# A change to a kernel

A Trainium2 kernel in raw Bass. Each change is traced through the code before it is run; then its result is given, and at the end why.

## The inputs

From the reference program:

~~~python
kernel_name = 'mk_gnn_resnorm_d1_gnn_r32_3bf533'
~~~

The reference program's inputs, by name, type and shape:

~~~text
x: float32 [3125, 128]
src: int32 [100000]
dst: int32 [100000]
edge_type_8: int32 [100000]
node_type_8: int32 [3125]
L0_gnn_Wk: float32 [2, 8, 128, 128]
L0_gnn_Wq: float32 [2, 8, 128, 128]
L0_gnn_Wv: float32 [2, 8, 128, 128]
L0_gnn_Wa: float32 [2, 8, 128, 128]
L0_gnn_pri: float32 [2, 8, 8]
L0_gnn_Watt: float32 [2, 8, 8, 16, 16]
L0_gnn_Wmsg: float32 [2, 8, 8, 16, 16]
L0_gnn_skip: float32 [2, 8]
L0_gnn_ln_g: float32 [2, 128]
L0_gnn_ln_b: float32 [2, 128]
L0_gnn_Wff: float32 [128, 128]
L0_gnn_bff: float32 [128]
~~~

## The kernel

This version passes the check below. Parts that the changes do not touch are left out, as marked.

~~~python
from contextlib import ExitStack, contextmanager
import numpy as np
import concourse.bass as bass
from concourse import mybir
F32 = mybir.dt.float32
BF16 = mybir.dt.bfloat16
I32 = mybir.dt.int32
ALU = mybir.AluOpType
ACT = mybir.ActivationFunctionType
AX = mybir.AxisListType
ds = bass.ds
P = 128
NODES, HID = 3125, 128
EDGES = 100000
HEADS, HS = 8, 16
TYPES, RELS, LAYERS = 8, 8, 2
EPS = 1e-5
NP = 125
NT = NODES // NP
BT = 5
NBATCH = NT // BT
BN = BT * NP
KEY_CUT = 3 * NP
EP = 125
EC = EDGES // EP
EB = 4
BLOCKS = EDGES // EB
ROW_TILES = 4
GR = ROW_TILES * P
GROUPS = -(-(BLOCKS + NODES) // GR)
ROWS = GROUPS * GR
TILES = ROWS // P
SLOTS = ROW_TILES * EB
RC = ROWS // P
HALF = TILES // 2
# ... lines 36 to 45 stand in the diff
FLOOR = -1e29
RESET = -1e31
class Steps:
    def __init__(self, engine, sem):
        self.engine, self.sem, self.count, self.steps = engine, sem, 0, 0
    def step(self, instruction):
        instruction.then_inc(self.sem, 1)
        self.count = self.count + 1
        self.steps += 1
    def wait(self):
        self.engine.wait_ge(self.sem, self.count)
    def chained(self, instruction):
        self.step(instruction)
        self.wait()
    @contextmanager
    def loop(self, trips, steps_each):
        start, steps = self.count, self.steps
# ... lines 63 to 66 left out
        self.count = start + trips * steps_each
START, DMA_START = 1, 16
class Arena:
    def __init__(self, whole):
        self.whole, self.used = whole, 0
    def take(self, shape, dt=F32, rows=P):
        count = int(np.prod(shape))
        words = -(-count * (2 if dt == BF16 else 4) // 64) * 16
        ap = self.whole[0:rows, self.used:self.used + words]
        self.used += words
        if dt != F32:
            ap = ap.bitcast(dt)
        ap = ap[:, 0:count]
        if len(shape) > 1:
            names = "abcd"[:len(shape)]
            ap = ap.rearrange(f"p ({' '.join(names)}) -> p {' '.join(names)}", **dict(zip(names, shape)))
        return ap
def build(nc, x, src, dst, etype, ntype, Wk, Wq, Wv, Wa, pri, Watt, Wmsg, skip, ln_g, ln_b, Wff, bff, out):
    ctx = ExitStack()
    with ctx:
        def sb(name, shape, dt=F32):
            return ctx.enter_context(nc.sbuf_tensor(name, shape, dt))
        def sem(name):
            return ctx.enter_context(nc.semaphore(name))
# ... lines 91 to 97 stand in the diff
        row_node_int = dram("row_node_int", [ROWS], I32)
        query_table = dram("query_table", [NODES + P, HID])
        line_table = dram("line_table", [NODES * RELS, LINE])
        row_table = dram("row_table", [ROWS, OUT_LINE])
# ... lines 102 to 114 stand in the diff
        alpha_part = sb("alpha_part", [NP, NT])
        alpha = sb("alpha", [NP, NT])
        type_col = sb("type_col", [NP, NT], I32)
        type_col_f = sb("type_col_f", [NP, NT])
        skip_sig = sb("skip_sig", [P, TYPES])
        weights = sb("weights", [P, TYPES, 4, HID])
# ... lines 121 to 126 left out
        info = sb("info", [NP, NT, 4], I32)
        block_of = sb("block_of", [P, TILES], I32)
        node_of = sb("node_of", [P, TILES])
        tile_base = sb("tile_base", [P, TILES])
        codes = sb("codes", [P, TILES * EB], I32)
        limit = sb("limit", [P, TILES * EB])
        first_nodes = sb("first_nodes", [1, TILES], I32)
# ... lines 134 to 137 left out
        lines = sb("lines", [P, 2, SLOTS, LINE])
        scratch = sb("scratch", [P, 1600])
        area = sb("area", [P, 12288])
        lines_arena = Arena(lines[:, :, :, :].rearrange("p a b c -> p (a b c)"))
        scratch_arena = Arena(scratch[:, :])
        area_arena = Arena(area[:, :])
# ... lines 144 to 160 stand in the diff
        held = lines_arena.take([2, RC])
        row_out = lines_arena.take([3, RC])
        node_int = lines_arena.take([RC], I32)
        last_col = lines_arena.take([2])
        last_row = lines_arena.take([P + 1], F32, 2)
        prior_row = lines_arena.take([P], F32, 2)
        prior_col = lines_arena.take([2])
        tile_rows = lines_arena.take([2, 2, P], F32, HALF)
        base_row = lines_arena.take([TILES], F32, 1)
        block_idx = [lines_arena.take([PART], I32) for _ in range(2)]
        block_in = [lines_arena.take([PART, 2 * EB], I32) for _ in range(2)]
        slot_ok = [lines_arena.take([PART, EB]) for _ in range(2)]
        last_idx = sb("last_idx", [NP, BT], I32)
        table_rows = [area_arena.take([RELS, LINE], F32, NP) for _ in range(BT)]
        query_out = area_arena.take([BT, HID], F32, NP)
        area_arena.used = 0
        last_rows = area_arena.take([BT, OUT_LINE], F32, NP)
# ... lines 178 to 185 left out
        head_t = area_arena.take([BN])
        area_arena.used = 0
        slot_idx = [sb(f"slot_idx{u}", [P, SLOTS], I32) for u in range(2)]
        window = [area_arena.take([ROW_TILES, HID]) for _ in range(2)]
        row_info = [area_arena.take([2, GR]) for _ in range(2)]
        spread = area_arena.take([ROW_TILES, P])
        score = [area_arena.take([ROW_TILES, EB, HEADS]) for _ in range(2)]
        row_max = [area_arena.take([ROW_TILES, HEADS]) for _ in range(2)]
        row_den = [area_arena.take([ROW_TILES, HEADS]) for _ in range(2)]
        prob = [area_arena.take([ROW_TILES, EB, HEADS]) for _ in range(2)]
        max_wide = area_arena.take([ROW_TILES, HEADS, HS])
        den_wide = area_arena.take([ROW_TILES, HEADS, HS])
        run_max = [area_arena.take([GR + 1]) for _ in range(2)]
        factor = area_arena.take([2, GR])
        scaled = area_arena.take([2, GR])
        run_sum = [area_arena.take([2, GR]) for _ in range(2)]
        out_rows = [sb(f"out_rows{u}", [P, ROW_TILES, OUT_LINE]) for u in range(2)]
# ... lines 203 to 209 stand in the diff
        s_emb_in = sem("emb_in")
        s_dve = sem("vector_steps")
# ... lines 212 to 220 stand in the diff
        s_info_dram = sem("node_info_out")
        s_info_in = sem("node_info_in")
        s_zeros = sem("zeros_ready")
        s_zero_out = sem("markers_zeroed")
        s_marks_out = sem("markers_out")
        s_marks_in = sem("markers_in")
        s_idx_vec = sem("index_vector")
# ... lines 228 to 233 left out
        s_blk_used = [sem(f"blocks_used{u}") for u in range(2)]
        s_rel = sem("relation_matrices_ready")
        s_et = sem("embedding_transposed")
        s_etc = sem("embedding_copied")
        s_mask = sem("masked_ready")
# ... lines 239 to 241 left out
        s_q = sem("queries_ready")
        s_qc = sem("queries_copied")
        s_q_out = sem("queries_out")
        s_tk = sem("key_lines_ready")
        s_tv = sem("value_lines_ready")
        s_tkc = sem("key_lines_copied")
        s_tvc = sem("value_lines_copied")
# ... lines 249 to 255 left out
        s_rq = sem("row_queries_ready")
        s_prod = sem("products_ready")
# ... lines 258 to 267 left out
        s_half_used = [sem(f"values_summed{k}") for k in range(2)]
        s_mt = sem("maximum_transposed")
        s_ut = sem("row_totals_transposed")
        s_run = sem("running_maximum_ready")
        s_grow = sem("growth_started")
        s_fac_in = sem("factor_exponents_ready")
        s_fac = sem("factors_ready")
        s_scaled = sem("totals_scaled")
        s_sums = sem("running_sums_ready")
        s_back = sem("rows_transposed_back")
        s_row = sem("rows_copied")
# ... lines 279 to 281 left out
        s_ag = sem("aggregates_ready")
        s_at = sem("aggregates_transposed")
        s_atc = sem("aggregates_copied")
        s_am = sem("masked_aggregates_ready")
        s_y = sem("outputs_ready")
        s_yu = sem("outputs_used")
        s_hu = sem("head_used")
# ... lines 289 to 292 left out
        s_emb = sem("embedding_ready")
        s_skip = sem("skip_exponentials_ready")
        s_gain = sem("gain_applied")
        s_ht = sem("head_transposed")
        s_htc = sem("head_copied")
        s_hy = sem("head_ready")
        s_xa = sem("input_again")
        s_var2 = sem("final_variance_ready")
# ... lines 301 to 307 stand in the diff
        def part_uses(u):
# ... lines 309 to 320 stand in the diff
                         (type_col[:, :], ntype.rearrange("(t p) -> p t", p=NP)),
                         (wff[:, :], Wff), (bff_row[:, :], bff.partition_broadcast(P))):
                with nc.allow_non_contiguous_dma("types of the nodes"):
                    sp.dma_start(t, a).then_inc(s_small_in, 16)
            def node_weights(l):
                for k, w in enumerate((Wk, Wv, Wq)):
                    sp.dma_start(weights[:, :, k, :], w[l].rearrange("t i o -> i t o")).then_inc(s_weights_in, 16)
                sp.wait_ge(s_rel, 1)
                for h in range(HEADS):
                    part = slice(h * HS, (h + 1) * HS)
                    for k, w in enumerate((Watt, Wmsg)):
                        sp.dma_start(rel_mats[part, k, :, part], w[l, h].rearrange("r i o -> i r o")).then_inc(s_weights_in, 16)
                    sp.dma_start(pri_scale[part, :], pri[l, h].partition_broadcast(HS)).then_inc(s_weights_in, 16)
            def output_weights(l):
                if l > 0:
                    sp.wait_ge(s_emb, START + NBATCH * l)
# ... lines 337 to 341 left out
            output_weights(0)
            sp.wait_ge(s_zeros, 1)
            sp.dma_start(query_table[NODES:NODES + P, :], zeros[:, :]).then_inc(s_pad_out, 16)
            sp.wait_ge(s_blocks_ready, 2)
            sp.dma_start(block_lines.rearrange("(p b) c -> p b c", p=EP), blk).then_inc(s_blocks_out, 16)
# ... lines 347 to 356 stand in the diff
            sp.dma_start(row_node.rearrange("k (p r) -> p k r", p=P), row_out[:, 0:2, :]).then_inc(s_rows_out, 16)
            sp.dma_start(row_block.rearrange("(p r) -> p r", p=P), row_out[:, 2, :]).then_inc(s_rows_out, 16)
            sp.dma_start(row_node_int.rearrange("(p r) -> p r", p=P), node_int).then_inc(s_rows_out, 16)
            sp.wait_ge(s_rows_out, 48)
            sp.dma_start(tile_rows[:, 0, :, :], row_node[0].rearrange("(k q p) -> q k p", k=2, p=P)).then_inc(s_rows_in, 16)
            sp.dma_start(tile_rows[:, 1, :, :], row_block.rearrange("(k q p) -> q k p", k=2, p=P)).then_inc(s_rows_in, 16)
            with nc.allow_non_contiguous_dma("first rows of the tiles"):
                sp.dma_start(base_row, row_node[0:1, :].rearrange("o (t p) -> o t p", p=P)[:, :, 0]).then_inc(s_rows_in, 16)
                sp.dma_start(first_nodes[:, :], row_node_int.rearrange("(o t p) -> o t p", o=1, p=P)[:, :, 0]).then_inc(s_rows_in, 16)
            def node_stores(l):
                with sp.Fori(0, NBATCH) as b:
                    for j in range(BT):
                        sp.wait_ge(s_tkc, START + (l * NBATCH + b) * BT + (j + 1))
                        sp.wait_ge(s_tvc, START + (l * NBATCH + b) * BT + (j + 1))
                        sp.dma_start(line_table.rearrange("(t p r) c -> t p (r c)", p=NP, r=RELS)[ds(b * BT + j, 1)].rearrange("o p c -> p (o c)"),
                                     table_rows[j].rearrange("p r c -> p (r c)")).then_inc(s_t_out[j], 16)
                    sp.wait_ge(s_qc, START + l * NBATCH + b + 1)
                    sp.dma_start(query_table[0:NODES, :].rearrange("(t p) d -> p t d", p=NP)[:, ds(b * BT, BT), :],
                                 query_out).then_inc(s_q_out, 16)
            def edge_loads(l, g, half, u, first):
                if not first:
                    sp.wait_ge(s_prod, START + l * GROUPS + g - 1)
                sp.dma_start(slot_idx[u][:, :], codes[:, ds(g * SLOTS, SLOTS)]).then_inc(s_idx_in[u], 16)
                if not first:
                    sp.wait_ge(s_rq, START + l * GROUPS + g - 1)
                    sp.wait_ge(s_fac_in, START + l * GROUPS + g - 1)
                for t in range(ROW_TILES):
                    node = sp.value_load(first_nodes[0:1, ds(g * ROW_TILES + t, 1)], min_val=0, max_val=NODES - 1)
                    sp.dma_start(window[u][:, t, :], query_table[ds(node, P), :]).then_inc(s_win_in[u], 16)
                sp.dma_start(row_info[u], row_node.rearrange("k (g r) -> g k r", r=GR)[ds(g, 1)].rearrange("o k r -> (o k) r").partition_broadcast(P)).then_inc(s_ri_in[u], 16)
            for l in range(LAYERS):
# ... lines 388 to 392 left out
                if l == 0:
                    sp.wait_ge(s_rows_in, 16 * BLK_LOADS)
                    for u in range(2):
                        sp.wait_ge(s_blk_used[u], START + NBATCH)
# ... lines 397 to 401 left out
                with sp.Fori(0, PAIRS) as i:
                    edge_loads(l, 1 + 2 * i, i, 1, False)
                    edge_loads(l, 2 + 2 * i, i + 1, 0, False)
            with sp.Fori(0, NBATCH) as b:
                sp.wait_ge(s_res, START + b)
                sp.wait_ge(s_lr_in, 16 * BT * (NBATCH * (LAYERS - 1) + b + 1))
                sp.dma_start(x_again, x.rearrange("(t p) d -> p t d", p=NP)[:, ds(b * BT, BT), :]).then_inc(s_xa, 16)
                sp.wait_ge(s_res, START + b + 1)
                sp.dma_start(out.rearrange("(t p) d -> p t d", p=NP)[:, ds(b * BT, BT), :], result).then_inc(s_out, 16)
            sp.wait_ge(s_out, DMA_START + 16 * NBATCH)
        @block.gpsimd
        def _(pool):
            own = Steps(pool, s_pool)
            def turn_counted():
                pool.sem_inc(s_turns, 1)
# ... lines 417 to 442 stand in the diff
                for u in range(2):
                    pool.wait_ge(s_blk_used[u], START + b)
                    pool.tensor_copy(block_idx[u], block_of[:, ds((2 * b + u) * PART, PART)]).then_inc(s_blk_idx[u], 1)
                    pool.wait_ge(s_blk_idx[u], b + 1)
                    turn_counted()
                    for t in range(PART):
                        pool.indirect_dma_start(out=block_in[u][:, t, :], out_offset=None, in_=block_lines,
                                                in_offset=bass.IndirectOffsetOnAxis(ap=block_idx[u][:, t:t + 1], axis=0)
                                                ).then_inc(s_blk_in[u], 16)
            def gathers(l, g, half, u, first):
                pool.wait_ge(s_idx_in[u], 16 * (l * part_uses(u) + half + 1))
                for k in range(SLOTS):
                    if k in (0, SLOTS // 2):
                        if not first:
                            pool.wait_ge(s_half_used[k * 2 // SLOTS], START + l * GROUPS + g - 1)
                        turn_counted()
                    pool.indirect_dma_start(out=lines[:, u, k, :], out_offset=None, in_=line_table,
                                            in_offset=bass.IndirectOffsetOnAxis(ap=slot_idx[u][:, k:k + 1], axis=0)
                                            ).then_inc(s_kv_in[u], 16)
            for l in range(LAYERS):
                for j in range(BT):
                    pool.wait_ge(s_t_out[j], DMA_START + 16 * NBATCH * (l + 1))
                gathers(l, 0, 0, 0, True)
                with pool.Fori(0, PAIRS) as i:
                    gathers(l, 1 + 2 * i, i, 1, False)
                    gathers(l, 2 + 2 * i, i + 1, 0, False)
                for u in range(2):
                    pool.wait_ge(s_row_out[u], DMA_START + 16 * (l + 1) * part_uses(u))
                with pool.Fori(0, NBATCH) as b:
                    pool.wait_ge(s_ag, START + l * NBATCH + b)
                    pool.tensor_copy(last_idx[:, :], info[:, ds(b * BT, BT), 3]).then_inc(s_li, 1)
                    pool.wait_ge(s_li, l * NBATCH + b + 1)
                    turn_counted()
                    for j in range(BT):
                        pool.indirect_dma_start(out=last_rows[:, j, :], out_offset=None, in_=row_table,
                                                in_offset=bass.IndirectOffsetOnAxis(ap=last_idx[:, j:j + 1], axis=0)
                                                ).then_inc(s_lr_in, 16)
        @block.tensor
        def _(pe):
            def bank(k, rows, a, b):
                return ps[0:rows, k, a:b]
# ... lines 484 to 512 stand in the diff
                mm.then_inc(ready, 1)
            def node_stage(l):
                pe.wait_ge(s_rel, l + 2)
                pe.wait_ge(s_weights_in, 16 * NODE_LOADS * (l + 1))
                if l == 0:
                    pe.wait_ge(s_block_of, 3)
                def batch_transposed(b):
                    n = l * NBATCH + b
                    pe.wait_ge(s_etc, START + n)
                    pe.wait_ge(s_cur, n + 1)
                    transposed(current, s_et)
                def turn(b, more):
                    n = l * NBATCH + b
                    pe.wait_ge(s_mask, START + n + 1)
                    pe.wait_ge(s_tkc, START + n * BT)
                    pe.wait_ge(s_tvc, START + n * BT)
                    for k in range(2):
                        for part, (lo, hi) in enumerate(((0, KEY_CUT), (KEY_CUT, BN))):
                            for t in range(TYPES):
                                mm = pe.matmul(bank(2 + 2 * k + part, P, 0, hi - lo), weights[:, t, k, :], masked[:, t, lo:hi],
                                               start=(t == 0), stop=(t == TYPES - 1))
                        mm.then_inc(s_kt, 1)
                    pe.wait_ge(s_qc, START + n)
                    for j in range(BT):
                        for t in range(TYPES):
                            mm = pe.matmul(wide(6, NP, j * HID, (j + 1) * HID), masked[:, t, j * NP:(j + 1) * NP], weights[:, t, 2, :],
                                           start=(t == 0), stop=(t == TYPES - 1))
                    mm.then_inc(s_q, 1)
# ... lines 541 to 543 left out
                    for j in range(BT):
                        for k, (ready, copied) in enumerate(((s_tk, s_tkc), (s_tv, s_tvc))):
                            pe.wait_ge(copied, START + n * BT + j)
                            for half in range(2):
                                mm = pe.matmul(bank(2 + 2 * k + half, NP, 0, 512), kv_t[:, k, j * NP:(j + 1) * NP],
                                               rel_mats[:, k, half * 4:half * 4 + 4, :].rearrange("p r d -> p (r d)"), start=True, stop=True)
                            mm.then_inc(ready, 1)
# ... lines 551 to 554 left out
            def row_queries(l, g, half, u):
                pe.wait_ge(s_win_in[u], 16 * ROW_TILES * (l * part_uses(u) + half + 1))
                pe.wait_ge(s_spread, l * GROUPS + g + 1)
                pe.wait_ge(s_prod, START + l * GROUPS + g)
                for t in range(ROW_TILES):
                    mm = pe.matmul(bank(0, P, t * P, (t + 1) * P), spread[:, t, :], window[u][:, t, :], start=True, stop=True)
                mm.then_inc(s_rq, 1)
            def transposes(l, g, u, first):
                G = l * GROUPS + g
                pe.wait_ge(s_maxw, G + 1)
                if not first:
                    pe.wait_ge(s_fac_in, START + G)
                for t in range(ROW_TILES):
                    mm = pe.transpose(bank(5, P, t * P, (t + 1) * P), max_wide[:, t, :, :].rearrange("p h c -> p (h c)"), ident[:, :])
                mm.then_inc(s_mt, 1)
                if not first:
                    pe.wait_ge(s_scaled, START + G - 1)
                for half in range(2):
                    pe.wait_ge(s_pv, 2 * G + half + 1)
                    for t in range(half * ROW_TILES // 2, (half + 1) * ROW_TILES // 2):
                        for k in range(EB):
                            mm = pe.matmul(bank(1 + 2 * u, P, t * P, (t + 1) * P), lines[:, u, t * EB + k, HID:LINE], ident[:, :],
                                           start=(k == 0), stop=(k == EB - 1))
                    mm.then_inc(s_half_used[half], 1)
                pe.wait_ge(s_denw, G + 1)
                for t in range(ROW_TILES):
                    mm = pe.transpose(bank(2 + 2 * u, P, t * P, (t + 1) * P), den_wide[:, t, :, :].rearrange("p h c -> p (h c)"), ident[:, :])
                mm.then_inc(s_ut, 1)
            def back(l, g, u, first):
                G = l * GROUPS + g
                pe.wait_ge(s_sums, START + 2 * G + 2)
                if not first:
                    pe.wait_ge(s_row, START + G)
                for t in range(ROW_TILES):
                    pe.transpose(bank(6, P, t * P, (t + 1) * P), run_sum[u][:, 0, t * P:(t + 1) * P], ident[:, :])
                for t in range(ROW_TILES):
                    mm = pe.matmul(bank(7, P, t * HEADS, (t + 1) * HEADS), run_sum[u][:, 1, t * P:(t + 1) * P], head_pick[:, :], start=True, stop=True)
                mm.then_inc(s_back, 1)
            def edge_stage(l):
                pe.wait_ge(s_tkc, START + NT * (l + 1))
# ... lines 595 to 610 left out
            def output_stage(l):
# ... lines 612 to 619 left out
                def outputs(b):
# ... lines 621 to 623 left out
                    for j in range(BT):
                        for t in range(TYPES):
                            mm = pe.matmul(wide(2, NP, j * HID, (j + 1) * HID), masked[:, t, j * NP:(j + 1) * NP], weights[:, t, 3, :],
                                           start=(t == 0), stop=(t == TYPES - 1))
                    mm.then_inc(s_y, 1)
                def head_transposed(b):
                    pe.wait_ge(s_emb, START + l * NBATCH + b + 1)
                    pe.wait_ge(s_htc, START + b)
                    for j in range(BT):
                        mm = pe.transpose(wide(6, P, j * P, j * P + NP), current[:, j, :], ident[0:NP, 0:NP])
                    mm.then_inc(s_ht, 1)
                def head(b):
                    pe.wait_ge(s_htc, START + b + 1)
                    pe.wait_ge(s_hu, START + b)
                    for j in range(BT):
                        mm = pe.matmul(wide(4, NP, j * HID, (j + 1) * HID), head_t[:, j * NP:(j + 1) * NP], wff[:, :], start=True, stop=True)
# ... lines 640 to 665 left out
        def _(act):
# ... lines 667 to 720 left out
            def sums_widened(l, g, u, first):
                G = l * GROUPS + g
                act.wait_ge(s_den, G + 1)
                if not first:
                    act.wait_ge(s_ut, START + G)
                act.activation(den_wide, row_den[u].unsqueeze(3).broadcast_to([P, ROW_TILES, HEADS, HS]), copy).then_inc(s_denw, 1)
            def rows_stored(l, g, half, u):
                G = l * GROUPS + g
                act.wait_ge(s_back, START + G + 1)
                act.wait_ge(s_row_out[u], DMA_START + 16 * (l * part_uses(u) + half))
                act.activation(out_rows[u][:, :, 0:HID], ps[:, 6, :].rearrange("p (t d) -> p t d", t=ROW_TILES), copy)
                act.activation(out_rows[u][:, :, HID:OUT_LINE],
                               ps[:, 7, 0:ROW_TILES * HEADS].rearrange("p (t d) -> p t d", t=ROW_TILES), copy).then_inc(s_row, 1)
                act.wait_ge(s_row, START + G + 1)
# ... lines 735 to 755 left out
            def output_stage(l):
# ... lines 757 to 759 left out
                def aggregates(b):
                    n = l * NBATCH + b
                    act.wait_ge(s_at, START + n + 1)
                    act.wait_ge(s_am, START + n)
                    copied_wide(emb_t[:, :].rearrange("p (t c) -> p t c", t=BT), 0, P, NP, s_atc)
                def gates(b):
                    n = l * NBATCH + b
                    act.wait_ge(s_y, n + 1)
                    act.wait_ge(s_yu, START + n)
                    act.activation(gate, ps[0:NP, 2:4, :].rearrange("p a c -> p (a c)")[:, 0:BT * HID].rearrange("p (t c) -> p t c", t=BT),
                                   ACT.Sigmoid).then_inc(s_ye, 1)
                def head_copied(b):
                    act.wait_ge(s_ht, b + 1)
                    act.wait_ge(s_hy, START + b)
# ... lines 774 to 790 left out
                with act.Fori(0, NBATCH - 3) as b:
# ... lines 792 to 801 left out
        @block.vector
        def _(dve):
            own = Steps(dve, s_dve)
            chained = own.chained
            def blocks4(ap):
# ... lines 807 to 818 stand in the diff
            dve.wait_ge(s_small_in, 64)
# ... lines 820 to 859 stand in the diff
                own.step(dve.tensor_tensor_scan(held[:, k, :], mark[:, k, :], mark[:, k, :], 0.0, ALU.max, ALU.max))
            own.wait()
# ... lines 862 to 868 stand in the diff
            for k in range(2):
                own.step(dve.tensor_scalar(held[:, k, :], held[:, k, :], prior_col[:, k:k + 1], None, ALU.max))
            own.wait()
            dve.tensor_scalar(row_out[:, 0, :], held[:, 0, :], -1.0, None, ALU.add).then_inc(s_rows_ready, 1)
            dve.tensor_scalar(row_out[:, 1, :], mark[:, 0, :], 0.0, RESET, ALU.is_gt, ALU.mult).then_inc(s_rows_ready, 1)
            chained(dve.tensor_tensor(row_out[:, 2, :], row_iota[:, :], held[:, 1, :], ALU.subtract))
            dve.tensor_scalar(row_out[:, 2, :], row_out[:, 2, :], float(BLOCKS - 1), None, ALU.min).then_inc(s_rows_ready, 1)
            dve.tensor_copy(node_int, row_out[:, 0, :]).then_inc(s_rows_ready, 1)
            dve.wait_ge(s_pe_idx, 6)
            dve.tensor_copy(block_of[:, :], ps[:, 5, 0:TILES]).then_inc(s_block_of, 1)
            dve.tensor_copy(node_of[:, :], ps[:, 4, 0:TILES]).then_inc(s_block_of, 1)
            dve.tensor_scalar(tile_base[:, :], ps[:, 6, 0:TILES], part_index[:, 0:1], None, ALU.add).then_inc(s_block_of, 1)
            dve.wait_ge(s_block_of, 3)
            def masks(b, types=range(TYPES)):
                for t in types:
                    ins = dve.scalar_tensor_tensor(out=masked[:, t, :], in0=type_row[:, ds(b * BN, BN)], scalar=float(t),
                                                   in1=emb_t[:, :], op0=ALU.is_equal, op1=ALU.mult)
                return ins
            def slot_part(b, u):
# ... lines 888 to 890 left out
                dve.wait_ge(s_blk_used[u], START + b)
                dve.tensor_copy(codes[:, slots].rearrange("p (t k) -> p t k", k=EB), block_in[u][:, :, 0:EB])
                chained(dve.tensor_tensor(slot_ok[u], block_in[u][:, :, EB:2 * EB], node_of[:, tiles].unsqueeze(2).broadcast_to([P, PART, EB]), ALU.is_equal))
                dve.tensor_scalar(limit[:, slots], slot_ok[u].rearrange("p t k -> p (t k)"), 2 * OFF, -OFF, ALU.mult, ALU.add).then_inc(s_blk_used[u], 1)
            def node_stage(l):
                dve.wait_ge(s_weights_in, 16 * NODE_LOADS * (l + 1))
                chained(dve.tensor_scalar(pri_scale[:, :], pri_scale[:, :], float(HS) ** -0.5, None, ALU.mult))
                dve.tensor_tensor(rel_mats[:, 0, :, :], rel_mats[:, 0, :, :],
                                  pri_scale[:, :].unsqueeze(2).broadcast_to([P, RELS, HID]), ALU.mult).then_inc(s_rel, 1)
                def turn(b, more):
                    n = l * NBATCH + b
                    if more:
                        dve.wait_ge(s_etc, START + n + 2)
                        dve.wait_ge(s_q, START + n + 1)
                    for j in range(BT):
                        if more and 2 * j < TYPES:
                            ins = masks(b + 1, (2 * j, 2 * j + 1))
                            if 2 * j + 2 == TYPES:
                                ins.then_inc(s_mask, 1)
                        dve.wait_ge(s_tv, START + n * BT + j + 1)
                        dve.wait_ge(s_t_out[j], DMA_START + 16 * n)
                        dve.tensor_copy(table_rows[j][:, :, HID:LINE], ps[0:NP, 4:6, :].rearrange("p a (r d) -> p (a r) d", d=HID)).then_inc(s_tvc, 1)
# ... lines 913 to 915 left out
                dve.wait_ge(s_etc, START + l * NBATCH + 1)
                dve.wait_ge(s_q, START + l * NBATCH)
                masks(0).then_inc(s_mask, 1)
# ... lines 919 to 921 left out
            def spreads(l, g, half, u):
                G = l * GROUPS + g
                dve.wait_ge(s_ri_in[u], 16 * (l * part_uses(u) + half + 1))
                dve.wait_ge(s_rq, START + G)
                for t in range(ROW_TILES):
                    ins = dve.tensor_scalar(spread[:, t, :], row_info[u][:, 0, t * P:(t + 1) * P],
                                            tile_base[:, ds(g * ROW_TILES + t, 1)], None, ALU.is_equal)
                ins.then_inc(s_spread, 1)
            def scores(l, g, half, u):
# ... lines 931 to 933 left out
                dve.wait_ge(s_rq, START + G + 1)
                dve.tensor_tensor(keys.rearrange("p (t k) d -> p t k d", k=EB), keys.rearrange("p (t k) d -> p t k d", k=EB),
                                  ps[:, 0, :].rearrange("p (t d) -> p t d", d=HID).unsqueeze(2).broadcast_to([P, ROW_TILES, EB, HID]),
                                  ALU.mult).then_inc(s_prod, 1)
                dve.wait_ge(s_prod, START + G + 1)
                flat = score[u].rearrange("p t k h -> p (t k) h")
                dve.tensor_reduce(flat, keys.rearrange("p s (h c) -> p s h c", c=HS), AX.X, ALU.add).then_inc(s_sum, 1)
# ... lines 941 to 944 left out
                dve.tensor_reduce(row_max[u], score[u].rearrange("p t k h -> p t h k"), AX.X, ALU.max).then_inc(s_mx, 1)
# ... lines 946 to 948 left out
                dve.tensor_tensor(score[u], score[u], row_max[u].unsqueeze(2).broadcast_to([P, ROW_TILES, EB, HEADS]),
                                  ALU.subtract).then_inc(s_diff, 1)
# ... lines 951 to 968 left out
            def weighted(l, g, u):
# ... lines 970 to 972 left out
                for half in range(2):
                    part = slice(half * SLOTS // 2, (half + 1) * SLOTS // 2)
                    values = lines[:, u, part, HID:LINE].rearrange("p s (h c) -> p s h c", c=HS)
# ... lines 976 to 1023 left out
            def output_stage(l):
# ... lines 1025 to 1030 left out
                def aggregates(b):
# ... lines 1032 to 1036 left out
                    for j in range(BT):
                        ins = dve.tensor_tensor(agg[:, j, :].rearrange("p (h c) -> p h c", c=HS), last_rows[:, j, 0:HID].rearrange("p (h c) -> p h c", c=HS),
# ... lines 1039 to 1112 left out
~~~

## The check

Each version is built for the chip and then run in the instruction-level simulator with its race detector on. The run must end, and the outputs must be finite and agree with the reference within bounds. A version can fail by a data race, a semaphore race, a deadlock, NaN or inf, wrong values, a read of memory that it has not written, or a refusal by the build. The simulator fills memory that was never written with NaN and refuses most reads of bytes that still belong to an earlier tile. The race detector takes semaphore waits and drains, with what follows from them, as order. Queue order serves between TensorE's matmuls and transposes, except in the row-tile case below; on another engine it does not order a compute instruction's write after an earlier compute instruction's read, whatever the distance. It also counts as data races, when nothing orders them, two engines on one PSUM bank and 32-partition quadrant, reads included; two matmuls from different row tiles of one tiling mode into one bank and quadrant; and two Pool instructions in which different Q7 cores both read or both write the same 16 partitions, the cores being counted from each operand's start partition. A wait on an engine's compute instruction covers its earlier compute instructions. Most reads of SBUF or PSUM bytes last written under another tensor's name are refused, padding included.

## Change 1, to the kernel above

~~~diff
--- before.py
+++ after.py
@@ -36,10 +36,11 @@
 PAIRS = (GROUPS - 1) // 2
 assert GROUPS % 2 == 1 and TILES % (2 * NBATCH) == 0
 PART = TILES // (2 * NBATCH)
-LO = 64
-HI = -(-NODES // LO)
-CHUNK = 50
-CHUNK_PAIRS = EC // CHUNK // 2
+CHUNK = 32
+CHUNKS = EDGES // CHUNK
+SAMPLES = EC // CHUNK
+ST = -(-NODES // P)
+assert EC % CHUNK == 0 and SAMPLES <= P
 LINE = 2 * HID
 OUT_LINE = HID + HEADS
 OFF = 1e30
@@ -91,7 +92,7 @@
         def dram(name, shape, dt=F32):
             return nc.dram_tensor(name, shape, dt, kind="Internal").ap()
         block_lines = dram("block_lines", [BLOCKS, 2 * EB], I32)
-        node_info = dram("node_info", [HI * LO, 4], I32)
+        node_info = dram("node_info", [ST * P, 4], I32)
         markers = dram("markers", [ROWS, 2], I32)
         row_node = dram("row_node", [2, ROWS])
         row_block = dram("row_block", [ROWS])
@@ -102,13 +103,16 @@
         ident = sb("ident", [P, P])
         zeros = sb("zeros", [P, P])
         primer = sb("primer", [1, BT + 4, 16])
-        before = sb("before", [HI, HI])
+        before = sb("before", [P, P])
+        next_one = sb("next_one", [P, P])
+        wrap_one = sb("wrap_one", [P, P])
+        ones = sb("ones", [P, P])
         head_pick = sb("head_pick", [P, HEADS])
         part_index = sb("part_index", [P, 1])
-        ones_row = sb("ones_row", [1, P])
-        iota_hi = sb("iota_hi", [P, HI], BF16)
-        iota_lo = sb("iota_lo", [P, LO], BF16)
-        node_iota = sb("node_iota", [HI, LO])
+        ones_bf = sb("ones_bf", [P, P], BF16)
+        iota_hi = sb("iota_hi", [P, ST], BF16)
+        iota_lo = sb("iota_lo", [P, P], BF16)
+        node_iota = sb("node_iota", [P, ST])
         row_iota = sb("row_iota", [P, RC])
         emb = sb("emb", [NP, NT, HID])
         type_row = sb("type_row", [P, NODES])
@@ -144,17 +148,20 @@
         dst_i = lines_arena.take([EC], I32, EP)
         src_i = lines_arena.take([EC], I32, EP)
         ety_i = lines_arena.take([EC], I32, EP)
-        dst_hi_i = scratch_arena.take([EC], I32, EP)
         blk = lines_arena.take([EC // EB, 2 * EB], I32, EP)
-        onehot_lo = [lines_arena.take([CHUNK, LO], BF16, EP) for _ in range(2)]
-        dst_hi = scratch_arena.take([EC], BF16, EP)
-        dst_lo = scratch_arena.take([EC], BF16, EP)
-        onehot_hi = [area_arena.take([CHUNK, HI], BF16, EP) for _ in range(2)]
+        digits_i = scratch_arena.take([2, SAMPLES], I32, EP)
+        digits = scratch_arena.take([2, SAMPLES], BF16, EP)
+        hi_here = scratch_arena.take([SAMPLES, ST], BF16, EP)
+        hi_above = scratch_arena.take([SAMPLES, ST], BF16, EP)
+        lo_above = area_arena.take([SAMPLES, P], BF16, EP)
+        chunk_dst = area_arena.take([ST, CHUNK], I32)
+        starts_later = area_arena.take([ST, CHUNK])
         area_arena.used = 0
-        counts = sb("counts", [HI, 10, LO])
-        counts_int = sb("counts_int", [HI, 3, LO], I32)
-        info_pack = sb("info_pack", [HI, LO, 4], I32)
-        tot = sb("tot", [HI, 2])
+        counts = sb("counts", [P, 10, ST])
+        counts_int = sb("counts_int", [P, 2, ST], I32)
+        start_of = sb("start_of", [P, ST + 1])
+        chunk_i = sb("chunk_i", [P, ST], I32)
+        info_pack = sb("info_pack", [P, ST, 4], I32)
         lines_arena.used = 0
         mark_i = lines_arena.take([RC, 2], I32)
         mark = lines_arena.take([2, RC])
@@ -203,7 +210,8 @@
         ps = ctx.enter_context(nc.psum_tensor("ps", [P, 8, 512], F32))
         s_const = sem("const_ready")
         s_turns = sem("gather_turns")
-        s_edges_in = sem("edges_in")
+        s_dst_in = sem("destinations_in")
+        s_edges_in = sem("sources_and_relations_in")
         s_weights_in = sem("weights_in")
         s_small_in = sem("small_in")
         s_late_in = sem("output_weights_in")
@@ -212,9 +220,9 @@
         s_act = sem("scalar_steps")
         s_pool = sem("pool_steps")
         s_pe_idx = sem("index_products")
-        s_dst_split = sem("destinations_split")
-        s_hot = [sem(f"onehots_ready{u}") for u in range(2)]
-        s_hist = [sem(f"histogram_chunk{u}") for u in range(2)]
+        s_hot = sem("sample_onehots_ready")
+        s_chunk = sem("chunk_indices_ready")
+        s_chunk_in = sem("chunks_in")
         s_blocks_ready = sem("block_lines_ready")
         s_blocks_out = sem("block_lines_out")
         s_info_ready = sem("node_info_ready")
@@ -301,7 +309,7 @@
         s_sd2 = sem("final_deviation_ready")
         s_res = sem("result_ready")
         s_out = sem("result_out")
-        N_CONST = 10
+        N_CONST = 12
         BLK_LOADS = 4
         NODE_LOADS = 3 + 3 * HEADS
         block = ctx.enter_context(nc.Block())
@@ -309,12 +317,12 @@
             return PAIRS + 1 if u == 0 else PAIRS
         @block.sync
         def _(sp):
-            for s in (*s_half_used, *s_hist, *s_blk_used, s_etc, s_tkc, s_tvc, s_qc, s_mask, s_tk, s_tv, s_et, s_q, s_rq, s_fac_in, s_ut, s_scaled, s_back, s_row, s_res, s_ag, s_emb, s_sums, s_prod, s_mt, s_at, s_atc, s_am, s_yu, s_hu, s_htc, s_hy):
+            for s in (*s_half_used, *s_blk_used, s_etc, s_tkc, s_tvc, s_qc, s_mask, s_tk, s_tv, s_et, s_q, s_rq, s_fac_in, s_ut, s_scaled, s_back, s_row, s_res, s_ag, s_emb, s_sums, s_prod, s_mt, s_at, s_atc, s_am, s_yu, s_hu, s_htc, s_hy):
                 sp.sem_inc(s, START)
+            for t, a, done in ((dst_i, dst, s_dst_in), (src_i, src, s_edges_in), (ety_i, etype, s_edges_in)):
+                sp.dma_start(t, a.rearrange("(p c) -> p c", p=EP)).then_inc(done, 16)
             for k, s in enumerate((*s_t_out, s_q_out, *s_row_out, s_out)):
                 sp.dma_start(primer[:, k, :], x[0:1, 0:16]).then_inc(s, DMA_START)
-            for t, a in ((dst_i, dst), (src_i, src), (ety_i, etype)):
-                sp.dma_start(t, a.rearrange("(p c) -> p c", p=EP)).then_inc(s_edges_in, 16)
             sp.dma_start(emb[:, :, :], x.rearrange("(t p) d -> p t d", p=NP)).then_inc(s_emb_in, 16)
             type_int = masked[:, :, :].rearrange("p a b -> p (a b)")[:, 0:NODES].bitcast(I32)
             for t, a in ((type_int, ntype.partition_broadcast(P)),
@@ -347,10 +355,10 @@
             sp.dma_start(markers.rearrange("(p k r) c -> p k (r c)", p=P, k=4),
                          zeros[:, 0:RC // 2].bitcast(I32).unsqueeze(1).broadcast_to([P, 4, RC // 2])).then_inc(s_zero_out, 16)
             sp.wait_ge(s_info_ready, 4)
-            sp.dma_start(node_info.rearrange("(p c) k -> p c k", p=HI), info_pack[:, :, :]).then_inc(s_info_dram, 16)
+            sp.dma_start(node_info.rearrange("(t p) k -> p t k", p=P), info_pack[:, :, :]).then_inc(s_info_dram, 16)
             sp.wait_ge(s_info_dram, 16)
             sp.dma_start(info[:, :, :], node_info[0:NODES, :].rearrange("(t p) k -> p t k", p=NP)).then_inc(s_info_in, 16)
-            sp.wait_ge(s_marks_out, 16 * NT)
+            sp.wait_ge(s_marks_out, 16 * ST)
             sp.wait_ge(s_blocks_out, 16)
             sp.dma_start(mark_i, markers.rearrange("(p r) c -> p r c", p=P)).then_inc(s_marks_in, 16)
             sp.wait_ge(s_rows_ready, 4)
@@ -417,26 +425,34 @@
             def const(instruction):
                 instruction.then_inc(s_const, 1)
             pool.iota(ident[:, :], [[1, P]], base=0, channel_multiplier=-1, allow_small_or_imprecise_dtypes=True).then_inc(s_pool, 1)
-            pool.iota(before[:, :], [[1, HI]], base=0, channel_multiplier=-1, allow_small_or_imprecise_dtypes=True).then_inc(s_pool, 1)
+            pool.iota(before[:, :], [[1, P]], base=0, channel_multiplier=-1, allow_small_or_imprecise_dtypes=True).then_inc(s_pool, 1)
             pool.memset(head_pick[:, :], 0.0).then_inc(s_pool, 1)
             own.count = 3
             own.wait()
-            const(pool.iota(iota_hi[:, :], [[1, HI]], base=0, channel_multiplier=0, allow_small_or_imprecise_dtypes=True))
-            const(pool.iota(iota_lo[:, :], [[1, LO]], base=0, channel_multiplier=0, allow_small_or_imprecise_dtypes=True))
+            const(pool.tensor_scalar(next_one[:, :], before[:, :], -1.0, None, ALU.is_equal))
+            const(pool.tensor_scalar(wrap_one[:, :], before[:, :], float(P - 1), None, ALU.is_equal))
+            pool.wait_ge(s_const, 2)
+            const(pool.iota(iota_hi[:, :], [[1, ST]], base=0, channel_multiplier=0, allow_small_or_imprecise_dtypes=True))
+            const(pool.iota(iota_lo[:, :], [[1, P]], base=0, channel_multiplier=0, allow_small_or_imprecise_dtypes=True))
             const(pool.tensor_scalar(ident[:, :], ident[:, :], 0.0, None, ALU.is_equal))
             const(pool.tensor_scalar(before[:, :], before[:, :], 0.0, None, ALU.is_gt))
             const(pool.affine_select(out=head_pick[:, :], in_=head_pick[:, :], compare_op=ALU.not_equal, fill=1.0,
                                      base=0, pattern=[[-HS, HEADS]], channel_multiplier=1))
             const(pool.iota(part_index[:, :], [[0, 1]], base=0, channel_multiplier=1, allow_small_or_imprecise_dtypes=True))
-            const(pool.memset(ones_row[:, :], 1.0))
-            const(pool.iota(node_iota[:, :], [[1, LO]], base=1, channel_multiplier=LO, allow_small_or_imprecise_dtypes=True))
+            const(pool.memset(ones[:, :], 1.0))
+            const(pool.memset(ones_bf[:, :], 1.0))
+            const(pool.iota(node_iota[:, :], [[P, ST]], base=0, channel_multiplier=1, allow_small_or_imprecise_dtypes=True))
             const(pool.iota(row_iota[:, :], [[1, RC]], base=0, channel_multiplier=RC, allow_small_or_imprecise_dtypes=True))
-            const(pool.memset(tot[:, :], 0.0))
-            pool.wait_ge(s_info_in, 16)
+            pool.wait_ge(s_chunk, 1)
+            for t in range(ST):
+                pool.indirect_dma_start(out=chunk_dst[:, t, :], out_offset=None, in_=dst.rearrange("(c e) -> c e", e=CHUNK),
+                                        in_offset=bass.IndirectOffsetOnAxis(ap=chunk_i[:, t:t + 1], axis=0)).then_inc(s_chunk_in, 16)
+            pool.wait_ge(s_info_ready, 4)
             pool.wait_ge(s_zero_out, 16)
-            for t in range(NT):
-                pool.indirect_dma_start(out=markers, out_offset=bass.IndirectOffsetOnAxis(ap=info[:, t, 0:1], axis=0),
-                                        in_=info[:, t, 1:3], in_offset=None).then_inc(s_marks_out, 16)
+            for t in range(ST):
+                n = min(P, NODES - t * P)
+                pool.indirect_dma_start(out=markers, out_offset=bass.IndirectOffsetOnAxis(ap=info_pack[0:n, t, 0:1], axis=0),
+                                        in_=info_pack[0:n, t, 1:3], in_offset=None).then_inc(s_marks_out, 16)
             pool.wait_ge(s_blocks_out, 16)
             pool.wait_ge(s_block_of, 2)
             with pool.Fori(0, NBATCH) as b:
@@ -484,29 +500,26 @@
             def wide(k, rows, a, b):
                 return bank(k + a // 512, rows, a % 512, (b - 1) % 512 + 1)
             pe.wait_ge(s_const, N_CONST)
-            pe.wait_ge(s_zeros, 1)
-            onehot_zero = zeros[0:EP, :].bitcast(BF16)
-            pe.matmul(bank(0, HI, 0, LO), onehot_zero[:, 0:HI], onehot_zero[:, 0:LO], start=True, stop=False, skip_group_check=True)
-            with pe.Fori(0, CHUNK_PAIRS) as i:
-                for u in range(2):
-                    pe.wait_ge(s_hot[u], i + 1)
-                    for c in range(CHUNK):
-                        mm = pe.matmul(bank(0, HI, 0, LO), onehot_hi[u][:, c, :], onehot_lo[u][:, c, :],
-                                       start=False, stop=False, skip_group_check=True)
-                    mm.then_inc(s_hist[u], 1)
-            pe.matmul(bank(0, HI, 0, LO), onehot_zero[:, 0:HI], onehot_zero[:, 0:LO], start=False, stop=True, skip_group_check=True).then_inc(s_pe_idx, 1)
-            for k in range(2):
-                pe.wait_ge(s_idx_vec, k + 1)
-                pe.matmul(bank(1, HI, k, k + 1), before[:, :], tot[:, k:k + 1], start=True, stop=True).then_inc(s_pe_idx, 1)
+            pe.wait_ge(s_hot, 1)
+            for j in range(SAMPLES):
+                pe.matmul(bank(0, P, 0, ST), ones_bf[0:EP, :], hi_above[:, j, :], start=(j == 0), stop=False)
+                mm = pe.matmul(bank(0, P, 0, ST), lo_above[:, j, :], hi_here[:, j, :], start=False, stop=(j == SAMPLES - 1))
+            mm.then_inc(s_pe_idx, 1)
+            pe.wait_ge(s_idx_vec, 1)
+            pe.matmul(bank(1, P, 0, ST), next_one[:, :], start_of[:, 0:ST], start=True, stop=False)
+            pe.matmul(bank(1, P, 0, ST), wrap_one[:, :], start_of[:, 1:ST + 1], start=False, stop=True).then_inc(s_pe_idx, 1)
+            pe.wait_ge(s_idx_vec, 2)
+            pe.matmul(bank(2, P, 0, ST), before[:, :], counts[:, 7, :], start=True, stop=True)
+            pe.matmul(bank(2, P, ST, 2 * ST), ones[:, :], counts[:, 7, :], start=True, stop=True).then_inc(s_pe_idx, 1)
             pe.wait_ge(s_idx_vec, 3)
-            pe.transpose(bank(2, 2, 0, P), last_col, ident[:, :]).then_inc(s_pe_idx, 1)
+            pe.transpose(bank(0, 2, 0, P), last_col, ident[:, :]).then_inc(s_pe_idx, 1)
             pe.wait_ge(s_idx_vec, 4)
             pe.transpose(bank(3, P, 0, 2), prior_row, ident[0:2, 0:2]).then_inc(s_pe_idx, 1)
             pe.wait_ge(s_rows_in, 16 * BLK_LOADS)
             for k in range(2):
                 for h in range(2):
                     mm = pe.transpose(bank(4 + k, P, h * HALF, (h + 1) * HALF), tile_rows[:, k, h, :], ident[0:HALF, 0:HALF])
-            pe.matmul(bank(6, P, 0, TILES), ones_row[:, :], base_row, start=True, stop=True).then_inc(s_pe_idx, 1)
+            pe.matmul(bank(6, P, 0, TILES), ones[0:1, :], base_row, start=True, stop=True).then_inc(s_pe_idx, 1)
             def transposed(source, ready):
                 for j in range(BT):
                     mm = pe.transpose(wide(0, P, j * P, j * P + NP), source[:, j, :], ident[0:NP, 0:NP])
@@ -807,12 +820,24 @@
                 return ap.rearrange("p (b k) -> p b k", k=EB)
             dve.memset(zeros[:, :], 0.0).then_inc(s_zeros, 1)
             dve.memset(rel_mats[:, :, :, :], 0.0).then_inc(s_rel, 1)
-            dve.wait_ge(s_edges_in, 48)
-            chained(dve.tensor_single_scalar(dst_hi_i, dst_i, 6, ALU.logical_shift_right))
-            dve.tensor_copy(dst_hi, dst_hi_i).then_inc(s_dst_split, 1)
-            dve.wait_ge(s_dst_split, 1)
-            chained(dve.tensor_single_scalar(dst_hi_i, dst_i, LO - 1, ALU.bitwise_and))
-            dve.tensor_copy(dst_lo, dst_hi_i).then_inc(s_dst_split, 1)
+            dve.wait_ge(s_dst_in, 16)
+            samples = dst_i.rearrange("p (j e) -> p j e", e=CHUNK)[:, :, 0]
+            own.step(dve.tensor_single_scalar(digits_i[:, 0, :], samples, P.bit_length() - 1, ALU.logical_shift_right))
+            own.step(dve.tensor_single_scalar(digits_i[:, 1, :], samples, P - 1, ALU.bitwise_and))
+            own.wait()
+            chained(dve.tensor_copy(digits, digits_i))
+            dve.wait_ge(s_const, N_CONST)
+            def against(out, k, iota, n, op):
+                return dve.tensor_tensor(out, iota[0:EP, :].unsqueeze(1).broadcast_to([EP, SAMPLES, n]),
+                                         digits[:, k, :].unsqueeze(2).broadcast_to([EP, SAMPLES, n]), op)
+            against(lo_above, 1, iota_lo, P, ALU.is_gt)
+            against(hi_here, 0, iota_hi, ST, ALU.is_equal)
+            against(hi_above, 0, iota_hi, ST, ALU.is_gt).then_inc(s_hot, 1)
+            chunk, later, end, first_block, last_block, some, span, rows, ahead, row_start = (counts[:, k, :] for k in range(10))
+            dve.wait_ge(s_pe_idx, 1)
+            chained(dve.tensor_scalar(chunk, ps[:, 0, 0:ST], -1.0, 0.0, ALU.add, ALU.max))
+            dve.tensor_copy(chunk_i[:, :], chunk).then_inc(s_chunk, 1)
+            dve.wait_ge(s_edges_in, 32)
             dve.scalar_tensor_tensor(out=blk[:, :, 0:EB], in0=blocks4(src_i), scalar=float(RELS), in1=blocks4(ety_i),
                                      op0=ALU.mult, op1=ALU.add).then_inc(s_blocks_ready, 1)
             dve.tensor_copy(blk[:, :, EB:2 * EB], blocks4(dst_i)).then_inc(s_blocks_ready, 1)
@@ -820,40 +845,31 @@
             type_int = masked[:, :, :].rearrange("p a b -> p (a b)")[:, 0:NODES].bitcast(I32)
             chained(dve.tensor_copy(type_row[:, :], type_int))
             chained(dve.tensor_copy(type_col_f[:, :], type_col[:, :]))
-            dve.wait_ge(s_const, N_CONST)
-            dve.wait_ge(s_dst_split, 2)
-            with dve.Fori(0, CHUNK_PAIRS) as i:
-                for u in range(2):
-                    dve.wait_ge(s_hist[u], START + i)
-                    for digits, iota, hot, n in ((dst_hi, iota_hi, onehot_hi[u], HI), (dst_lo, iota_lo, onehot_lo[u], LO)):
-                        ins = dve.tensor_tensor(hot, digits[:, ds((2 * i + u) * CHUNK, CHUNK)].unsqueeze(2).broadcast_to([EP, CHUNK, n]),
-                                                iota[0:EP, :].unsqueeze(1).broadcast_to([EP, CHUNK, n]), ALU.is_equal)
-                    ins.then_inc(s_hot[u], 1)
-            count, incl, end, start, first_block, last_block, some, rows, rows_incl, row_end = (counts[:, k, :] for k in range(10))
-            dve.wait_ge(s_pe_idx, 1)
-            chained(dve.tensor_copy(count, ps[0:HI, 0, 0:LO]))
-            chained(dve.tensor_tensor_scan(incl, count, count, 0.0, ALU.add, ALU.max))
-            dve.tensor_copy(tot[:, 0:1], incl[:, LO - 1:LO]).then_inc(s_idx_vec, 1)
+            dve.wait_ge(s_chunk_in, 16 * ST)
+            chained(dve.tensor_tensor(starts_later, node_iota[:, :].unsqueeze(2).broadcast_to([P, ST, CHUNK]), chunk_dst, ALU.is_gt))
+            own.step(dve.memset(start_of[:, ST:ST + 1], float(EDGES)))
+            chained(dve.tensor_reduce(later, starts_later, AX.X, ALU.add))
+            dve.scalar_tensor_tensor(out=start_of[:, 0:ST], in0=chunk, scalar=float(CHUNK), in1=later, op0=ALU.mult, op1=ALU.add).then_inc(s_idx_vec, 1)
+            dve.wait_ge(s_idx_vec, 1)
+            own.step(dve.tensor_copy(counts_int[:, 0, :], start_of[:, 0:ST]))
             dve.wait_ge(s_pe_idx, 2)
-            chained(dve.tensor_scalar(end, incl, ps[0:HI, 1, 0:1], None, ALU.add))
-            chained(dve.tensor_tensor(start, end, count, ALU.subtract))
-            chained(dve.tensor_copy(counts_int[:, 0, :], start))
-            chained(dve.tensor_scalar(counts_int[:, 1, :], end, -1.0, None, ALU.add))
+            chained(dve.tensor_copy(end, ps[:, 1, 0:ST]))
+            own.step(dve.tensor_scalar(counts_int[:, 1, :], end, -1.0, None, ALU.add))
+            chained(dve.tensor_tensor(some, end, start_of[:, 0:ST], ALU.is_gt))
             chained(dve.tensor_single_scalar(counts_int[:, 0:2, :], counts_int[:, 0:2, :], EB.bit_length() - 1, ALU.arith_shift_right))
-            chained(dve.tensor_copy(counts[:, 4:6, :], counts_int[:, 0:2, :]))
-            chained(dve.tensor_single_scalar(some, count, 0.0, ALU.is_gt))
-            chained(dve.tensor_tensor(rows, last_block, first_block, ALU.subtract))
-            chained(dve.tensor_tensor(rows, rows, some, ALU.mult))
-            chained(dve.tensor_scalar(rows, rows, 1.0, None, ALU.add))
-            chained(dve.tensor_tensor_scan(rows_incl, rows, rows, 0.0, ALU.add, ALU.max))
-            dve.tensor_copy(tot[:, 1:2], rows_incl[:, LO - 1:LO]).then_inc(s_idx_vec, 1)
+            chained(dve.tensor_copy(counts[:, 3:5, :], counts_int[:, 0:2, :]))
+            chained(dve.tensor_tensor(span, last_block, first_block, ALU.subtract))
+            chained(dve.tensor_tensor(span, span, some, ALU.mult))
+            dve.tensor_scalar(rows, span, 1.0, None, ALU.add).then_inc(s_idx_vec, 1)
             dve.wait_ge(s_pe_idx, 3)
-            chained(dve.tensor_scalar(row_end, rows_incl, ps[0:HI, 1, 1:2], -1.0, ALU.add, ALU.add))
-            chained(dve.tensor_tensor(start, row_end, rows, ALU.subtract))
-            chained(dve.tensor_scalar(start, start, 1.0, None, ALU.add))
-            chained(dve.tensor_tensor(end, start, first_block, ALU.subtract))
-            for k, values in enumerate((start, node_iota[:, :], end, row_end)):
-                dve.tensor_copy(info_pack[:, :, k], values).then_inc(s_info_ready, 1)
+            chained(dve.tensor_copy(later, ps[:, 2, ST:2 * ST]))
+            chained(dve.tensor_tensor_scan(ahead, later, later, 0.0, ALU.add, ALU.max))
+            chained(dve.tensor_tensor(ahead, ahead, later, ALU.subtract))
+            chained(dve.tensor_tensor(row_start, ahead, ps[:, 2, 0:ST], ALU.add))
+            dve.tensor_copy(info_pack[:, :, 0], row_start).then_inc(s_info_ready, 1)
+            dve.tensor_scalar(info_pack[:, :, 1], node_iota[:, :], 1.0, None, ALU.add).then_inc(s_info_ready, 1)
+            dve.tensor_tensor(info_pack[:, :, 2], row_start, first_block, ALU.subtract).then_inc(s_info_ready, 1)
+            dve.tensor_tensor(info_pack[:, :, 3], row_start, span, ALU.add).then_inc(s_info_ready, 1)
             dve.wait_ge(s_marks_in, 16)
             chained(dve.tensor_copy(mark, mark_i.rearrange("p r c -> p c r")))
             for k in range(2):
@@ -862,7 +878,7 @@
             dve.tensor_copy(last_col, held[:, :, RC - 1]).then_inc(s_idx_vec, 1)
             chained(dve.memset(last_row, 0.0))
             dve.wait_ge(s_pe_idx, 4)
-            chained(dve.tensor_copy(last_row[:, 1:P + 1], ps[0:2, 2, 0:P]))
+            chained(dve.tensor_copy(last_row[:, 1:P + 1], ps[0:2, 0, 0:P]))
             dve.tensor_tensor_scan(prior_row, last_row[:, 0:P], last_row[:, 0:P], 0.0, ALU.max, ALU.max).then_inc(s_idx_vec, 1)
             dve.wait_ge(s_pe_idx, 5)
             chained(dve.tensor_copy(prior_col, ps[:, 3, 0:2]))
~~~

### Trace

1. The hunks in order.
- Constants: CHUNK 32, CHUNKS 3125, SAMPLES 800/32 = 25, ST = 25; LO, HI and CHUNK_PAIRS go.
- node_info becomes [3200, 4].
- Constant tiles: before, next_one, wrap_one, ones, ones_bf; iotas and node_iota reshaped.
- Arenas: one-hot buffers become digits_i, digits, hi_here, hi_above (scratch), lo_above, chunk_dst, starts_later (area); counts, counts_int, info_pack resized; start_of and chunk_i new.
- Semaphores: s_dst_in, s_chunk, s_chunk_in new; s_hot single; s_hist and s_dst_split gone; N_CONST 12.
- SP: destination load moved first; node_info layout; s_marks_out count 16 * ST.
- Pool: constants, 25 gathers, scatter from info_pack; the wait on s_info_in is removed.
- PE: banks 0, 1, 2 and the last_col transpose to bank 0.
- DVE: sampled search replaces the histogram; last_row reads bank 0.

2. Does the new arithmetic find each node's first edge? `lo_above` is m > lo, `hi_here` t == hi, `hi_above` t > hi; the shift is 7. Bank 0 at [m, t] counts samples below node 128t + m. With count c, chunk is max(c - 1, 0), and `starts_later` counts the edges of that chunk below the node. Node 0 gives 0 + 0; pad node 3199 has c = 3125, chunk 3124, 32*3124 + 32 = 100000. For destinations in the sorted order that the old prefix sums also need, this is exact. Digits up to 127 are exact in bf16.

3. Is `end` right? `next_one` is one where m - k = -1, so m takes start_of[m+1, t]. `wrap_one` holds k = 0, m = 127 and takes start_of[0, t+1]. At t = 24 that is the memset EDGES. Node 3124 (m = 52, t = 24) reads pad node 3125, whose start is 100000. The values agree.

4. Row starts: `before` is k < m, the ones matmul gives each column total, and the scan minus `later` is exclusive. Index 7 of counts is `rows`, and 3:5 are first_block and last_block. row_start + span equals the old row_end. Pad nodes come after all real ones and are not scattered, since at t = 24 n = 53. Node numbers gain 1 in info_pack[:, :, 1], replacing the old base of 1.

5. Do the counts meet? Constants on s_const: next_one, wrap_one, then ten more, 12. s_pe_idx goes search 1, end 2, rows 3, last_col 4, prior 5, tiles 6; DVE waits for 1 to 6. s_idx_vec goes 1 to 4. s_chunk_in reaches 400, waited as 16 * ST; s_marks_out likewise. s_dst_in is 16 and s_edges_in 32 from two loads. Nothing printed waits for a larger number, so no wait is left short.

6. Overwrites on Pool: next_one and wrap_one read `before`, which a later instruction rewrites in place. `pool.wait_ge(s_const, 2)` stands between, so that is ordered.

7. PSUM: bank 0 is read by the chained `chunk` instruction before s_idx_vec reaches 3, which PE awaits before transposing last_col there. The next printed PE writes to bank 0 follow `pe.wait_ge(s_block_of, 3)`. Bank 2 holds two complete matmul groups in disjoint columns; the second start clears bits, not data, as the Trainium skill's PSUM page states, and nothing is added to the first later. Bank 1 is one two-matmul group. All are full-height tiles.

8. Space and first writers: scratch now takes 64 + 32 + 320 + 320 = 736 of 1600 words. The area takes 1600 + 800 + 800 = 3200 words, inside the later table_rows range. lo_above is read before s_pe_idx 1, chunk_dst is read after s_chunk_in, and starts_later is consumed by a chained reduce. All of info_pack and start_of is written before PE or a DMA reads them. mark_i overlaps dst_i, but SP awaits s_blocks_out first.

9. The DVE chain: own.step pairs are followed by a wait before the shift of counts_int; span is chained before rows reads it. PE's wait for s_idx_vec 1 also covers the memset of start_of, an earlier DVE instruction. The mixed F32/I32 comparison has the same operand kinds as the slot_ok instruction. No fault there.

10. What went with the removed Pool wait? SP still issues `sp.dma_start(info[:, :, :], node_info[0:NODES, :]...).then_inc(s_info_in, 16)`. The scatter now uses info_pack, ordered by `pool.wait_ge(s_info_ready, 4)`, so it no longer needs info. But is info read elsewhere? Yes: `pool.tensor_copy(last_idx[:, :], info[:, ds(b * BT, BT), 3])` in the output stage. Formerly `pool.wait_ge(s_info_in, 16)` early in Pool's stream covered that read.

11. Does another route order it? Pool's whole stream is printed with the diff: it waits for s_chunk, s_info_ready, s_zero_out, s_blocks_out, s_block_of, s_blk_used, s_blk_idx, s_idx_in, s_half_used, s_t_out, s_row_out, s_ag and s_li. None is incremented by the info load. SP issues the load, then waits for s_marks_out, s_blocks_out and later counts, never on s_info_in in the printed lines. s_info_dram covers the DRAM store, not the return load.

12. Could a later SP load stand in, since DVE waits for s_marks_in? The Trainium skill's DMA page says completion is not FIFO per issuing engine and that the same queue does not order two DMAs; only the full semaphore count shows that data landed. The mark_i wait may therefore not cover info. In time the load would land long before layer 0's output stage, so values would likely be right, but the detector looks for order. Whether an omitted SP, ACT or DVE line waits for s_info_in cannot be seen; the visible consumer lost its wait.

13. Weighing: the search, prefix sums, banks and counts hold. Most likely: The one fault is the unordered pair on info: SP's load writes it and Pool's copy to last_idx reads it with no wait on s_info_in. The forecast is a data race at the first output-stage batch.

Verdict before the run: it fails with a data race (chance of passing: 17 in 100).

### Result

The version failed with a semaphore race.

~~~text
SemaphoreRace: The program ends on core 0 but no engine of the core is ordered after these semaphore increments. Wait for each on core 0 before the program ends (a plain Pool drain also waits for Pool's own DMAs):
  semaphore $119 node_info_in: SP (I-141) (incremented it to 16)
~~~

## Trying a fix

Steps 10 to 13 found the missing order, though they forecast a data race: semaphore $119, node_info_in, is s_info_in, raised to 16 by the info load on SP (I-141). The repair must order an engine of the core after that increment; a wait on Pool covers its copy into last_idx as well.

~~~diff
--- before.py
+++ after.py
@@ -455,4 +455,5 @@
                                         in_=info_pack[0:n, t, 1:3], in_offset=None).then_inc(s_marks_out, 16)
             pool.wait_ge(s_blocks_out, 16)
+            pool.wait_ge(s_info_in, 16)
             pool.wait_ge(s_block_of, 2)
             with pool.Fori(0, NBATCH) as b:
~~~

Pool again awaits the full count of 16, after the 25 scatters and before any read of info, so both the increment and the later copy are ordered. SP issues the load before it waits for s_marks_out, and its own waits need only s_info_ready and s_info_dram, so no cycle of waits appears. The space is unchanged. What remains is a fault in the new search or the reused scratch space that this report hid; the traced arithmetic and counts speak against one. Chance of passing: 88 in 100.

The patched version passed the check.

The run confirms that waiting for 16 on Pool clears the report, though the patched version was not run on a chip. It cures the fault. The block gathers now stand behind the wait for the `info` load too; a wait just before the copy into `last_idx` would serve as well. The forecast's "need only s_info_ready and s_info_dram" is false: before the load SP also waits for `s_rel`, `s_zeros` and `s_blocks_ready`, none of which needs the new wait.

## Why change 1 failed

The rule comes from the message: some engine must be ordered after each such increment before the program ends. Before the change, Pool's wait for the scatter's own input supplied that order and also covered the later copy.

On a chip the unwaited increment alone is not shown to do harm. The read no longer has a wait of its own, though the waits and gathers of layer 0 make a stale read unlikely (not run).

The trace in hindsight. Steps 10 to 12 reached the cause. Step 13 went wrong: it took "The one fault is the unordered pair on info" and assumed the check would report it as a data race. Step 11 had already set down that SP waits "never on s_info_in in the printed lines" and that none of Pool's waits is served by the load, but did not ask what an increment with no waiter at all means for a semaphore check. In the printed code `s_info_in` appears after the change only at its declaration and in the load's `then_inc`, which pointed to a semaphore fault. The message names only the semaphore; no data race on `info` was reported although the program ran to its end, so the check took that pair as ordered. Step 11's list of Pool's waits leaves out `s_pool` and `s_const`; the info load increments neither, so its conclusion stands.

Step 9's "No fault there" holds: the patched version keeps those DVE lines and passed. Step 8's sums hold.

To carry over. When a change removes a wait because its nearest consumer moved to another buffer, list every remaining increment of that semaphore and every later reader of the old buffer: under this check a DMA's increment that no engine is ordered after by the end is itself a semaphore race, beside any data race on the buffer.
